# A change to a kernel

A Trainium2 kernel in raw Bass. Each change is traced through the code before it is run; then its result is given, and at the end why.

## The inputs

From the reference program:

~~~python
kernel_name = 'mk_audio_tower_d1_tok_audfeat512_r4_d92cd5'
~~~

The reference program's inputs, by name, type and shape:

~~~text
x: float32 [16, 750, 128]
L0_tok_W1: float32 [128, 512]
L0_tok_b1: float32 [512]
L0_tok_W2: float32 [512, 512]
L0_tok_b2: float32 [512]
L0_tok_W3: float32 [512, 1]
L0_tok_b3: float32 [1]
L0_attn_gamma: float32 [128]
L0_attn_beta: float32 [128]
L0_attn_wq1: float32 [512, 128]
L0_attn_wqd: float32 [512, 3]
L0_attn_wk1: float32 [512, 128]
L0_attn_wkd: float32 [512, 3]
L0_attn_wv1: float32 [512, 128]
L0_attn_wvd: float32 [512, 3]
L0_attn_wout: float32 [128, 512]
L0_ffn_gate_w: float32 [128, 16]
L0_ffn_w1: float32 [16, 128, 512]
L0_ffn_b1: float32 [16, 512]
L0_ffn_w2: float32 [16, 512, 128]
L0_ffn_b2: float32 [16, 128]
L0_ffn_sw1: float32 [128, 512]
L0_ffn_sb1: float32 [512]
L0_ffn_sw2: float32 [512, 128]
L0_ffn_sb2: float32 [128]
~~~

## The kernel

This version passes the check below. Parts that the changes do not touch are left out, as marked.

~~~python
import concourse.bass as bass
from concourse import mybir
from contextlib import ExitStack
F32 = mybir.dt.float32
F32R = mybir.dt.float32r
I32 = mybir.dt.int32
U32 = mybir.dt.uint32
BF16 = mybir.dt.bfloat16
ALU = mybir.AluOpType
ACT = mybir.ActivationFunctionType
AX_X = mybir.AxisListType.X
B, T, C = 16, 750, 128
N = T // 2
PT_ = 125
TT_, NT = T // PT_, N // PT_
D = 512
DC = D // 128
HEADS, DH = 8, 64
E = 16
TOK = B * N
CAP = TOK // E
NE = N + 1
# ... lines 23 to 28 stand in the diff
    if isinstance(value, int) and value <= 0:
        return
    eng.wait_ge(sem, value)
def wait_apart(eng, sem, value, passed):
    wait(eng, sem, value)
    if not isinstance(value, int):
        eng.sem_inc(passed, 1)
def cap(value, most):
    return min(value, most) if isinstance(value, int) else value
def valid(m):
    return not isinstance(m, int) or 0 <= m < B
def build(nc, x, tW1, tb1, tW2, tb2, tW3, tb3, gamma, beta, wq1, wqd, wk1, wkd, wv1, wvd, wout,
          gate_w, ew1, eb1, ew2, eb2, sw1, sb1, sw2, sb2, out):
    ctx = ExitStack()
    with ctx:
        ctx.enter_context(nc.allow_non_contiguous_dma(reason="short vectors, once"))
        def sb(name, shape, dt=F32):
            return ctx.enter_context(nc.sbuf_tensor(name, shape, dt))
        mid = ctx.enter_context(ExitStack())
        def sbm(name, shape, dt=F32):
            return mid.enter_context(nc.sbuf_tensor(name, shape, dt))
        def sem(name):
            return ctx.enter_context(nc.semaphore(name))
        z_dram = nc.dram_tensor("z_scratch", (2 * B, N), F32, kind="Internal").ap()
        table = nc.dram_tensor("token_table", (TOK, ROW), F32, kind="Internal").ap()
        table_b = table.rearrange("(b n) c -> b n c", n=N)
        bank = [ctx.enter_context(nc.psum_tensor(f"bank{i}", [128, 512], F32)) for i in range(8)]
        ident = sb("ident", [128, 128])
        gammac = sb("gammac", [128, 1])
        betac = sb("betac", [128, 1])
        sb1c = sb("sb1c", [128, DC])
        mhalf = sb("mhalf", [PT_, NT])
        probsT = sb("probsT", [128, 2 * N])
# ... lines 62 to 67 stand in the diff
        Hall = sb("Hall", [PT_, B, NT, C])
        sb2b = sb("sb2b", [PT_, C])
        SW2 = sb("SW2", [128, DC, 128])
        SW1 = sb("SW1", [128, D])
        qkd = sbm("qkd", [128, 2, DC, 3])
        vd = sbm("vd", [128, DC, 3])
        WQKT = sbm("WQKT", [128, 2, 2, D], F32R)
        WVT = sbm("WVT", [128, 2, D], F32R)
        WOT = sbm("WOT", [128, DC, 128])
        gate = sbm("gate", [128, E])
        nbias = sbm("nbias", [PT_, HEADS, N])
        grid0 = sbm("grid0", [PT_, N])
        grid1 = sbm("grid1", [PT_, N])
        csT = sbm("csT", [PT_, 2 * TT_, B])
        PASSES = ((0, 0), (0, 1), (1, 0))
        at = [0, DC * D, DC * D + 3 * D, DC * D + 4 * D]
        W2 = tTall[:, at[0]:at[1]].rearrange("p (k n) -> p k n", n=D)
        wraw = tTall[:, at[1]:at[2]].rearrange("p (n m d) -> p n m d", n=3, m=DC)
        woraw = tTall[:, at[2]:at[3]]
        out_rows = out.rearrange("b n c -> (b n) c")
        with ExitStack() as one:
            def sb_(name, shape, dt=F32):
                return one.enter_context(nc.sbuf_tensor(name, shape, dt))
            def sem(name):
                return one.enter_context(nc.semaphore(name))
            W1 = sb_("W1", [128, D])[:]
            W1hl = sb_("W1hl", [128, 2, D], F32R)
            W2hl = sb_("W2hl", [128, 2, DC, D], F32R)
            w3c = sb_("w3c", [128, DC])
            ones_k = sb_("ones_k", [128, 32])
            zacc = sb_("zacc", [128, 4, N])
            b1c = sb_("b1c", [128, DC])
            b2c = sb_("b2c", [128, DC])
            b3c = sb_("b3c", [B, 1])
            dist = sb_("dist", [PT_, N])
            zrow = sb_("zrow", [B, T])
            imp = sb_("imp", [B, T])
            isum = sb_("isum", [B, 2])
            ones_t = sb_("ones_t", [B, T])
            cs = sb_("cs", [B, T + 1])
            X = sb_("X", [PT_, 2, TT_, C])
# ... lines 109 to 113 left out
            diff = sb_("diff", [128, 128], I32)
# ... lines 115 to 122 left out
            s_sm = sem("s_same_expert_steps")
# ... lines 124 to 150 left out
            def _(sp):
# ... lines 152 to 156 left out
                sp.dma_start(b3c[:], tb3.rearrange("(o n) -> o n", o=1).broadcast_to([B, 1])).then_inc(s_w, 16)
                for n, w in enumerate((wq1, wk1, wv1)):
                    sp.dma_start(wraw[:, n], w.rearrange("(m p) d -> p m d", p=128)).then_inc(s_w2, 16)
                for n, w in enumerate((wqd, wkd)):
# ... lines 161 to 169 left out
                sp.dma_start(sb2b[:], sb2.rearrange("(o n) -> o n", o=1).broadcast_to([PT_, C])).then_inc(s_w2, 16)
# ... lines 171 to 190 left out
            def _(pool):
# ... lines 192 to 206 left out
                for h, slope in enumerate(slopes(HEADS)):
                    nc.gpsimd.tensor_scalar(nbias[:, h], dist[:], slope, None, ALU.mult).then_inc(s_pool, 1)
                    pool.wait_ge(s_pool, 9 + 2 * h)
                    nc.gpsimd.affine_select(out=nbias[:, h], in_=nbias[:, h], compare_op=ALU.is_ge, fill=MASKED,
                                            base=N - PT_, pattern=[[-1, N]], channel_multiplier=1).then_inc(s_pool, 1)
                nc.gpsimd.iota(diff[:], pattern=[[-1, 128]], base=128, channel_multiplier=1).then_inc(s_sm, 1)
                pool.wait_ge(s_sm, 3)
                nc.gpsimd.affine_select(out=before[:], in_=same[:], compare_op=ALU.is_gt, fill=0.0, base=0,
                                        pattern=[[1, 128]], channel_multiplier=-1).then_inc(s_bf, 1)
                pool.wait_ge(s_w2, 16 * OTHER_W)
                nc.gpsimd.tensor_scalar(qkd[:, 0], qkd[:, 0], -(DH ** -0.5), None, ALU.mult).then_inc(s_prep, 1)
            @block.tensor
            def _(pe):
                def layer1(g, p):
                    pe.wait_ge(s_xt, 2 * g + 2)
                    for m in range(DC):
                        wait(pe, s_g1, 4 * g + (m == DC - 1))
                        for n, (a, b) in enumerate(PASSES):
# ... lines 225 to 227 left out
                def layer2(g, p, ms):
                    pe.wait_ge(s_hs, 4 * g + 4)
                    for m in ms:
                        wait(pe, s_g2, 4 * g + m - 1)
                        for k in range(DC):
                            for n, (a, b) in enumerate(PASSES):
# ... lines 234 to 319 left out
            def _(dve):
# ... lines 321 to 347 left out
                    dve.wait_ge(s_setup, 4 + n)
                    nc.vector.tensor_tensor(W2hl[:, 1, :, half], W2[:, :, half], W2hl[:, 0, :, half],
                                            ALU.subtract).then_inc(s_ws, 1)
                dve.wait_ge(s_w2l, 16)
                split_w2(0)
                split_h(0, 0)
                dve.wait_ge(s_w, 16 * TOK_W)
                nc.vector.memset(ones_k[:], 1.0).then_inc(s_w3, 1)
                def weigh(g, s, i):
                    p = s % 2
                    for c in range(DC):
                        dve.wait_ge(s_g2, 4 * g + c + 1)
                        if c == 0:
                            wait(dve, s_z, i)
                            nc.vector.tensor_scalar(zacc[:, s], h2[:, p, 0], w3c[:, 0:1], None,
                                                    ALU.mult).then_inc(s_za, 1)
                        else:
                            dve.wait_ge(s_za, 4 * g + c)
                            nc.vector.scalar_tensor_tensor(out=zacc[:, s], in0=h2[:, p, c], scalar=w3c[:, c:c + 1],
                                                           in1=zacc[:, s], op0=ALU.mult, op1=ALU.add).then_inc(s_za, 1)
                def copy_z(i):
                    dve.wait_ge(s_z, i + 1)
                    wait(dve, s_zs, 16 * i)
                    nc.vector.tensor_copy(zsb[:], bank[6][:, :N]).then_inc(s_zc, 1)
                def two_batches(i):
                    for s in range(4):
                        g, p = 4 * i + s, s % 2
                        split_x(g + 1, 1 - p)
                        if isinstance(g, int) and g == 0:
                            split_w2(1)
                        if not isinstance(g, int) or g > 0:
                            weigh(g - 1, (s - 1) % 4, i if s else i - 1)
                        if s == 2 and not (isinstance(i, int) and i == 0):
                            copy_z(i - 1)
                        split_h(g + 1, 1 - p)
                two_batches(0)
                dve.wait_ge(s_sm, 1)
# ... lines 385 to 390 stand in the diff
                copy_z(B // 2 - 1)
                dve.wait_ge(s_sig, 1)
                nc.vector.tensor_scalar(imp[:], imp[:], TEMP, None, ALU.add).then_inc(s_zsum, 1)
                dve.wait_ge(s_zsum, 1)
                nc.vector.reduce_sum(isum[:, 0:1], imp[:], AX_X).then_inc(s_zsum, 1)
                dve.wait_ge(s_zsum, 2)
                nc.vector.reciprocal(isum[:, 1:2], isum[:, 0:1]).then_inc(s_zsum, 1)
                dve.wait_ge(s_zsum, 3)
                nc.vector.tensor_scalar(imp[:], imp[:], isum[:, 1:2], float(N), ALU.mult, ALU.mult).then_inc(s_zsum, 1)
                dve.wait_ge(s_zsum, 4)
                dve.wait_ge(s_pool, 8)
                nc.vector.tensor_tensor_scan(cs[:, 1:T + 1], ones_t[:], imp[:], 0.0, ALU.mult,
                                             ALU.add).then_inc(s_zsum, 1)
                dve.wait_ge(s_cp, 1)
                nc.vector.tensor_copy(csT[:].rearrange("p k b -> p (k b)"), bank[4][:PT_, :2 * TT_ * B])
        with ExitStack() as two:
            def sb_(name, shape, dt=F32):
                return two.enter_context(nc.sbuf_tensor(name, shape, dt))
            def sem(name):
                return two.enter_context(nc.semaphore(name))
            FIRST, LAST = -3, B + 1
            XPAD = N + 2
            XE = XPAD + 1
            SEG = (N, N + PT_, 0)
            LN = 7
            PW = 2 * N + 3
            TW = N + PT_
            X2 = sb_("X2", [PT_, 2, TT_, C])
            csb = sb_("csb", [PT_, 2 * TT_])
            cellmax = sb_("cellmax", [PT_, 2, N])
            overlap = sb_("overlap", [PT_, 2, N])
            Wt = sb_("Wt", [PT_, TT_, N])
            lnstat = sb_("lnstat", [PT_, NT, 6])
            lnmv = sb_("lnmv", [PT_, NT, 2])
            lnve = sb_("lnve", [PT_, NT])
            lnr = sb_("lnr", [PT_, NT])
            gstat = sb_("gstat", [PT_, NT, 6])
# ... lines 428 to 506 left out
            block = two.enter_context(nc.Block())
# ... lines 508 to 513 left out
            def _(sp):
                def body(b, u):
# ... lines 516 to 520 left out
                    if valid(m):
# ... lines 522 to 525 left out
                        sp.dma_start(probsT[m // 2 * E:(m // 2 + 1) * E, m % 2 * N:(m % 2 + 1) * N], pTs[:]
# ... lines 527 to 543 left out
            def _(pe):
# ... lines 545 to 556 left out
                def transpose_probs(b, c, q):
# ... lines 558 to 560 left out
                    for half, blocks in enumerate((((0, 0), (1, 0), (2, 0)), ((1, 1), (2, 1), (2, 2)))):
                        wait(pe, (s_pt0, s_pt1)[half], 2 * n + q)
                        for k, (i, j) in enumerate(blocks):
# ... lines 564 to 588 left out
                def project_qk(m, c, u):
                    pe.wait_ge(s_xt, m + 1)
                    for n, g in enumerate((G0, G1)):
# ... lines 592 to 599 left out
                        for n_, (a, x_) in enumerate(PASSES):
# ... lines 601 to 603 left out
                def project_v(m, c, u):
                    pe.wait_ge(s_qk, 8 * m + 2 * c + 1)
                    for n_, (a, x_) in enumerate(PASSES):
# ... lines 607 to 697 left out
                for n, (src, _) in enumerate(split_weights + [(woraw.rearrange("p (m d) -> p m d", m=DC), WOT)]):
# ... lines 699 to 703 left out
            def _(act):
                def exps(b, c, part):
                    n, r = 4 * b + c, c % 2
                    for k, (i, q) in enumerate(ORDER[part]):
                        w = (i + 1) * PT_
                        act.wait_ge(s_s, 6 * n + 2 * part + k + 1)
                        nc.scalar.activation(P[:, 2 * r + q, SEG[i]:SEG[i] + w], P[:, 2 * r + q, SEG[i]:SEG[i] + w],
                                             ACT.Exp, bias=nmax[:, 2 * r + q, i:i + 1], scale=-1.0,
                                             accum_out=psum_[:, r, i, q:q + 1]).then_inc(s_ex, 1)
                def copy_probs(b, c, q):
                    n, r = 4 * b + c, c % 2
                    wait(act, s_o, n - 1)
                    for half, w in enumerate((TW if q else N, TW)):
# ... lines 717 to 725 left out
                def body(b, u):
                    for h in range(HEADS):
# ... lines 728 to 777 left out
                        if isinstance(b, int) and (b, h) == (-2, 0):
                            for n, (_, dst) in enumerate(split_weights):
# ... lines 780 to 786 left out
            def _(pool):
# ... lines 788 to 792 left out
                def rsqrt(ve, r, mv, grow_, eps, s, n):
                    nc.gpsimd.tensor_scalar(ve[:], mv[:, :, 1], grow_, eps, ALU.mult, ALU.add).then_inc(s, 1)
                    pool.wait_ge(s, n + 1)
                    nc.gpsimd.tensor_tensor(r[:], ve[:], mhalf[:], ALU.pow).then_inc(s, 1)
                def ln_apply(dst, m, mv, r, s, n):
                    nc.gpsimd.tensor_tensor(dst[:, :, 0:C], Hall[:, m], mv[:, :, 0:1].broadcast_to([PT_, NT, C]),
                                            ALU.subtract).then_inc(s, 1)
                    pool.wait_ge(s, n + 3)
                    nc.gpsimd.tensor_tensor(dst[:, :, 0:C], dst[:, :, 0:C],
                                            r[:, :, None].broadcast_to([PT_, NT, C]), ALU.mult).then_inc(s, 1)
# ... lines 803 to 826 left out
            def _(dve):
# ... lines 828 to 833 left out
                def biased_max(b, c, part):
# ... lines 835 to 838 left out
                    for i, q in ORDER[part]:
                        w, at = (i + 1) * PT_, 0 if i else 2 * PT_
                        nc.vector.tensor_tensor_reduce(
                            out=P[:, 2 * r + q, SEG[i]:SEG[i] + w], in0=bS[q][:PT_, at:at + w],
                            in1=nbias[:, 2 * c + q, (2 - i) * PT_:N], scale=1.0, scalar=MASKED, op0=ALU.add,
                            op1=ALU.min, accum_out=nmax[:, 2 * r + q, i:i + 1]).then_inc(s_s, 1)
                def body(b, u):
                    for h in range(HEADS):
                        c, part = h // 2, h % 2
                        if isinstance(b, int) and (b, h) == (-2, 0):
                            for n, (_, dst) in enumerate(split_weights):
# ... lines 850 to 853 left out
                        if part == 1 and valid(m):
# ... lines 855 to 857 left out
                            nc.vector.tensor_tensor(OT[:, d].rearrange("p (t i) -> p t i", i=PT_),
                                                    bO[:, :N].rearrange("p (t i) -> p t i", i=PT_),
                                                    PT[:, d % 2, 1:4, N:TW], ALU.mult).then_inc(s_o, 1)
# ... lines 861 to 863 left out
                        if part == 1 and valid(m):
                            n = 4 * m + d
                            dve.wait_ge(s_vt0, n + 1)
                            nc.vector.scalar_tensor_tensor(out=tap1[:, 2], in0=G0[:, 1:N + 1], scalar=vd[:, d, 1:2],
                                                           in1=tap0[:, 2], op0=ALU.mult, op1=ALU.add
# ... lines 869 to 871 left out
                            nc.vector.scalar_tensor_tensor(out=VT[:], in0=G0[:, 2:N + 2], scalar=vd[:, d, 2:3],
                                                           in1=tap1[:, 2], op0=ALU.mult, op1=ALU.add
                                                           ).then_inc(s_vt, 1)
                        m, d = pair_before(b, c, 1)
                        if part == 0 and valid(m):
# ... lines 877 to 880 left out
                            nc.vector.tensor_copy(precw[:, d % 2], prec[:, d % 2, :, :, None].broadcast_to(
# ... lines 882 to 884 left out
                        if p in (0, 2, 4, 6) and valid(m):
                            for q in range(2):
# ... lines 887 to 889 left out
                                nc.vector.scalar_tensor_tensor(out=tap1[:, q], in0=ps[:, 1:N + 1],
                                                               scalar=qkd[:, q, d, 1:2], in1=tap0[:, q],
                                                               op0=ALU.mult, op1=ALU.add).then_inc(s_t1, 1)
                                dve.wait_ge(s_t1, n + 1)
                                wait(dve, s_sp, 8 * (m - 1) + 2 * d + 2)
                                nc.vector.scalar_tensor_tensor(out=QK[:, q, d], in0=ps[:, 2:N + 2],
                                                               scalar=qkd[:, q, d, 2:3], in1=tap1[:, q],
                                                               op0=ALU.mult, op1=ALU.add).then_inc(s_qk, 1)
                        if h == 0 and valid(b - 2):
                            m = b - 2
                            dve.wait_ge(s_le, m + 1)
                            nc.vector.reduce_sum(lsum[:], lg[:], AX_X).then_inc(s_lf, 1)
# ... lines 902 to 904 left out
                            nc.vector.tensor_tensor(row[:, :, C:ROW], lg[:],
                                                    lrec[:, :, None].broadcast_to([PT_, NT, E]),
                                                    ALU.mult).then_inc(s_lf, 1)
# ... lines 908 to 925 left out
                            nc.vector.tensor_tensor(xnThl[:, u, 1, 2:XPAD], xnT[:], xnThl[:, u, 0, 2:XPAD],
                                                    ALU.subtract).then_inc(s_xt, 1)
                        if h == 1 and valid(b - 2):
                            m = b - 2
                            dve.wait_ge(s_pp, m + 1)
                            wait(dve, s_ps, 16 * m)
                            nc.vector.tensor_copy(pTs[:], G1[:E, :N]).then_inc(s_pc, 1)
                        if h == 1 and valid(b + 3):
                            m = b + 3
                            wait(dve, s_wt, 6 * m)
                            nc.vector.tensor_copy(csb[:], csT[:, :, m]).then_inc(s_csb, 1)
                        if h == 3 and valid(b - 1):
                            m, base = b - 1, LN * (b - 1)
                            dve.wait_ge(s_wo, m + 1)
                            wait(dve, s_gp, 4 * m)
                            nc.vector.tensor_tensor(Hall[:, m], Hall[:, m],
                                                    G2[:PT_, :NT * C].rearrange("p (t c) -> p t c", c=C),
                                                    ALU.add).then_inc(s_g, 1)
                            wait_apart(dve, s_g, base + 1, s_on[0])
                            ln_stats(lambda t: Hall[:, m, t], gstat, gmv, s_g, base + 1)
                        if h == 7 and valid(b - 1):
                            m = b - 1
                            dve.wait_ge(s_lp, m + 1)
                            nc.vector.reduce_max(lmax[:], G1[:PT_, :NT * E].rearrange("p (t e) -> p t e", e=E),
                                                 AX_X).then_inc(s_lm, 1)
                            dve.wait_ge(s_lm, 2 * m + 1)
                            nc.vector.tensor_tensor(lg[:], G1[:PT_, :NT * E].rearrange("p (t e) -> p t e", e=E),
                                                    lmax[:, :, None].broadcast_to([PT_, NT, E]),
                                                    ALU.subtract).then_inc(s_lm, 1)
                bodies(dve, body)
        mid.close()
        EW1 = sb("EW1", [128, 2, D])
        EW2 = sb("EW2", [128, 2, DC, C])
        EB1 = sb("EB1", [128, 2, DC])
        EB2 = sb("EB2", [PT_, 2, C])
        with ExitStack() as three:
            def sb_(name, shape, dt=F32):
# ... lines 963 to 970 stand in the diff
            NSUB = 5
            SLOT = PT_ // NSUB
            NA = CAP // SLOT
            AW = 16
            COLS = TILES * PAIRS * E
            GE = 8
            NG = E // GE
            ROUND = 1.5 * 2.0 ** 23
            HALF = COLS // 2
            HOT_HALF = 3 + NA + SLOT
            HOT = 2 * HOT_HALF
            HOT_LISTS = HOT + NG + 1
# ... lines 983 to 994 stand in the diff
            ties = sb_("ties", [128, 2 * N])
            room = sb_("room", [128, 2])
            chosen = sb_("chosen", [128, 2 * N])
            place = sb_("place", [128, 2 * N])
            ones_r = sb_("ones_r", [128, 2 * N])
            quot = sb_("quot", [PT_, COLS])
            fa = sb_("fa", [PT_, COLS], BF16)
            fb = sb_("fb", [PT_, COLS], BF16)
            pidx = sb_("pidx", [PT_, 1])
            hotA = sb_("hotA", [PT_, COLS // GE, AW, GE], BF16)
            hotB = sb_("hotB", [PT_, SLOT, COLS], BF16)
            diagi = sb_("diagi", [128, GE], I32)
            diag = sb_("diag", [128, GE])
            picked = sb_("picked", [128, NG, SLOT, GE])
            lists = sb_("lists", [128, NG, SLOT])
            listT = sb_("listT", [SLOT, NG, AW, GE])
            spread = sb_("spread", [SLOT, 2 * PT_ - SLOT])
            slots = sb_("slots", [128, N])
            ends = sb_("ends", [128, TILES])
            passed = sb_("passed", [128, N])
            tile_of = sb_("tile_of", [128, E])
            ids = [[sb_(f"ids{r}_{k}", [PT_, 1], U32) for k in range(NT)] for r in range(RING)]
            tok = sb_("tok", [PT_, RING, NT, ROW])
            tokT = sb_("tokT", [128, 2, N])
            hE = sb_("hE", [128, 2, DC, N])
            score = sb_("score", [PT_, 2, NT])
            yE = sb_("yE", [PT_, 2, NT, C])
            CHOSEN_B, LIST_B, SMALL_B, IDX_B = (bank[0], bank[1]), (bank[3], bank[4]), bank[5], bank[1]
            SH_B, SY_B = (bank[6], bank[7]), bank[2]
            H_BANKS, TOK_B, Y_B = (0, 1, 3, 4), bank[5], (bank[2], bank[6])
            s_c = sem("s_pool_consts2")
            s_i = sem("s_dve_consts2")
            s_h = sem("s_shared_h_in_psum")
            s_hr = sem("s_shared_h_ready")
            s_y = sem("s_shared_y_in_psum")
            s_yc = sem("s_shared_y_copied")
            s_yr = sem("s_shared_sum_ready")
            s_out = [sem(f"s_shared_stored{u}") for u in range(RS)]
            s_hb = sem("s_shared_bias_added")
            s_n = sem("s_count_ready")
            s_tot = sem("s_total_in_psum")
            s_thr = sem("s_threshold_steps")
# ... lines 1037 to 1054 left out
            block = three.enter_context(nc.Block())
# ... lines 1056 to 1062 left out
            def load_expert(eng, e, u):
# ... lines 1064 to 1066 left out
                eng.dma_start(EB2[:, u], eb2[e].rearrange("(o n) -> o n", o=1).broadcast_to([PT_, C])
# ... lines 1068 to 1081 left out
            def _(pool):
# ... lines 1083 to 1094 left out
                def add_bias(b):
                    nc.gpsimd.tensor_tensor(Hall[:, b], Hall[:, b], sb2b[:, None, :].broadcast_to([PT_, NT, C]),
                                            ALU.add).then_inc(s_hb, 1)
                def add_shared(b):
                    pool.wait_ge(s_yc, b + 1)
                    pool.wait_ge(s_hb, b + 1)
                    nc.gpsimd.tensor_tensor(oS[:, b % RS], oS[:, b % RS], Hall[:, b], ALU.add).then_inc(s_yr, 1)
# ... lines 1102 to 1107 left out
                def scatter(e, r):
                    pool.wait_ge(s_ys, NT * (e + 1))
                    wait_apart(pool, s_sc, 16 * NT * e, s_on[1])
                    for k in range(NT):
                        nc.gpsimd.indirect_dma_start(
                            out=out_rows, out_offset=bass.IndirectOffsetOnAxis(ap=ids[r][k][:, 0:1], axis=0),
                            in_=yE[:, r % 2, k], in_offset=None, compute_op=ALU.add,
# ... lines 1115 to 1122 left out
                    add_shared(b)
                for b in range(B - RS, B):
                    pool.wait_ge(s_out[b % RS], 16 * (b // RS + 1))
                def turn(i):
                    for r in range(RING):
                        e = RING * i + r
                        scatter(e, r)
                        if exists(e + AHEAD):
                            gather(e + AHEAD, (r + AHEAD) % RING)
                turns(pool, turn)
                pool.wait_ge(s_sc, 16 * NT * E)
                for r in range(RING):
                    pool.wait_ge(s_ga[r], 16 * NT * (E // RING))
            @block.tensor
            def _(pe):
                def shared(n):
                    turn, q = n // 4, n % 4
                    if q < 2 and turn < B:
                        b = turn
                        for m in (2 * q, 2 * q + 1):
                            wait(pe, s_hr, 4 * b + m - 1)
                            nc.tensor.matmul(SH_B[m % 2][:, :N], SW1[:, m * 128:(m + 1) * 128],
                                             tTall[:, b * N:(b + 1) * N], start=True, stop=True).then_inc(s_h, 1)
                    if q >= 2 and turn > 0:
                        b = turn - 1
                        if q == 2:
                            pe.wait_ge(s_hr, 4 * b + 4)
                            wait(pe, s_yc, b)
                        for i in range(6 * (q - 2), 6 * (q - 1)):
                            t, k = i // DC, i % DC
                            last = nc.tensor.matmul(SY_B[:PT_, t * C:(t + 1) * C],
                                                    hS[:, b % 2, k, t * PT_:(t + 1) * PT_], SW2[:, k],
                                                    start=(k == 0), stop=(k == DC - 1))
                        if q == 3:
                            last.then_inc(s_y, 1)
                def shared_units(first, end):
                    for n in range(first, end):
# ... lines 1160 to 1167 stand in the diff
                pe.wait_ge(s_sel, 2)
                nc.tensor.matmul(SMALL_B[:, 2:3], same[:], cnt[:, 1:2], start=True, stop=True)
                nc.tensor.matmul(SMALL_B[:, 3:4], before[:], cnt[:, 2:3], start=True, stop=True).then_inc(s_m, 1)
                shared_units(done + 1, done + 4)
                pe.wait_ge(s_sel, 8)
                nc.tensor.matmul(SMALL_B[:, 4:5], before[:], place[:, 2 * N - 1:2 * N], start=True,
                                 stop=True).then_inc(s_m, 1)
                pe.wait_ge(s_sel, 9)
                for j in range(TILES):
                    last = nc.tensor.transpose(CHOSEN_B[j // 3][:PT_, (j % 3) * 128:(j % 3 + 1) * 128],
                                               chosen[:, j * PT_:(j + 1) * PT_], ident[:])
                last.then_inc(s_m, 1)
                shared_units(done + 4, done + 10)
                hotA2 = hotA[:].rearrange("p c a e -> p (c a e)")
                def collect(j, first, final):
                    for pair in range(PAIRS):
                        for g in range(NG):
                            c0 = j * PAIRS * E + pair * E + g * GE
                            last = nc.tensor.matmul(LIST_B[g][:, 0:SLOT * GE], hotA2[:, c0 * AW:(c0 + GE) * AW],
                                                    hotB[:, :, c0:c0 + GE], start=first and pair == 0,
                                                    stop=final and pair == PAIRS - 1)
                    return last
                pe.wait_ge(s_hot, HOT_HALF)
                pe.wait_ge(s_c, 3)
                for j in range(TILES // 2):
                    collect(j, j == 0, False)
                shared_units(done + 10, done + 13)
                pe.wait_ge(s_hot, HOT)
                for j in range(TILES // 2, TILES):
                    last = collect(j, False, j == TILES - 1)
                last.then_inc(s_m, 1)
                pe.wait_ge(s_hot, HOT_LISTS)
                for g in range(NG):
                    last = nc.tensor.transpose(SMALL_B[:SLOT, 8 + g * 128:8 + (g + 1) * 128], lists[:, g], ident[:])
# ... lines 1202 to 1208 stand in the diff
                    nc.tensor.matmul(IDX_B[:PT_, :NT * E], spread[:, at:at + PT_],
                                     listT[:, :, a:NA:NSUB].rearrange("b g k e -> b k g e"),
                                     start=(a == 0), stop=False)
                for k in range(NT):
                    last = nc.tensor.matmul(IDX_B[:PT_, k * E:(k + 1) * E], passed[:, k * PT_:(k + 1) * PT_],
                                            tile_of[:], start=False, stop=(k == NT - 1))
                last.then_inc(s_m, 1)
                shared_units(done + 13, UNITS)
                def transpose_tokens(e, r, turn):
                    pe.wait_ge(s_ga[r], 16 * NT * (turn + 1))
                    wait(pe, s_tc, e)
                    for k in range(NT):
                        last = nc.tensor.transpose(TOK_B[:, k * PT_:(k + 1) * PT_], tok[:, r, k, 0:C],
                                                   ident[:PT_, :PT_])
                    last.then_inc(s_tp, 1)
                def turn(i):
                    for r in range(RING):
                        e, u = RING * i + r, r % 2
                        pe.wait_ge(s_ew[u], 16 * 4 * (2 * i + r // 2 + 1))
                        pe.wait_ge(s_tc, e + 1)
                        for m in range(DC):
                            nc.tensor.matmul(bank[H_BANKS[m]][:, :N], EW1[:, u, m * 128:(m + 1) * 128], tokT[:, u],
                                             start=True, stop=True).then_inc(s_eh, 1)
                        if exists(e + 1):
                            transpose_tokens(e + 1, (r + 1) % RING, i + (r == RING - 1))
                        pe.wait_ge(s_ehr, 4 * e + 4)
                        wait(pe, s_yb, e - 1)
                        for t in range(NT):
                            for k in range(DC):
                                last = nc.tensor.matmul(Y_B[u][:PT_, t * C:(t + 1) * C],
                                                        hE[:, u, k, t * PT_:(t + 1) * PT_], EW2[:, u, k],
                                                        start=(k == 0), stop=(k == DC - 1))
                        last.then_inc(s_ey, 1)
                transpose_tokens(0, 0, 0)
                pe.wait_ge(s_idx, 1)
                pe.wait_ge(s_yc, B)
                turns(pe, turn)
            @block.scalar
            def _(act):
                def gelu_shared(b):
                    u = b % 2
                    for m in range(DC):
                        act.wait_ge(s_h, 4 * b + m + 1)
                        if m == 0:
                            wait(act, s_y, b - 1)
                        nc.scalar.activation(hS[:, u, m], SH_B[m % 2][:, :N], ACT.Gelu_apprx_tanh,
                                             bias=sb1c[:, m:m + 1]).then_inc(s_hr, 1)
                def copy_shared(b):
                    act.wait_ge(s_y, b + 1)
                    wait(act, s_out[b % RS], 16 * (b // RS))
                    nc.scalar.copy(oS[:, b % RS], SY_B[:PT_, :NT * C].rearrange("p (t c) -> p t c", c=C)
                                   ).then_inc(s_yc, 1)
                for b in range(B + 1):
                    if b < B:
                        gelu_shared(b)
                    if b > 0:
                        copy_shared(b - 1)
                def turn(i):
                    for r in range(RING):
                        e, u = RING * i + r, r % 2
                        for m in range(DC):
                            act.wait_ge(s_eh, 4 * e + m + 1)
                            nc.scalar.activation(hE[:, u, m], bank[H_BANKS[m]][:, :N], ACT.Gelu_apprx_tanh,
                                                 bias=EB1[:, u, m:m + 1]).then_inc(s_ehr, 1)
# ... lines 1273 to 1304 stand in the diff
                                        accum_out=cnt[:, 2:3]).then_inc(s_sel, 1)
                dve.wait_ge(s_sel, 2)
                dve.wait_ge(s_c, 1)
                nc.vector.tensor_tensor_scan(ties[:], ones_r[:], tied[:], 0.0, ALU.mult, ALU.add).then_inc(s_sel, 1)
                dve.wait_ge(s_m, 1)
                nc.vector.tensor_scalar(room[:, 0:1], SMALL_B[:, 2:3], -1.0, float(CAP), ALU.mult,
                                        ALU.add).then_inc(s_sel, 1)
                dve.wait_ge(s_sel, 4)
                nc.vector.tensor_tensor(room[:, 1:2], room[:, 0:1], SMALL_B[:, 3:4], ALU.subtract).then_inc(s_sel, 1)
                dve.wait_ge(s_sel, 5)
                nc.vector.scalar_tensor_tensor(out=ties[:], in0=ties[:], scalar=room[:, 1:2], in1=tied[:],
                                               op0=ALU.is_le, op1=ALU.mult).then_inc(s_sel, 1)
                dve.wait_ge(s_sel, 6)
                nc.vector.tensor_tensor(chosen[:], over[:], ties[:], ALU.add).then_inc(s_sel, 1)
                dve.wait_ge(s_sel, 7)
                nc.vector.tensor_tensor_scan(place[:], ones_r[:], chosen[:], 0.0, ALU.mult, ALU.add).then_inc(s_sel, 1)
                dve.wait_ge(s_sel, 8)
                dve.wait_ge(s_m, 2)
                nc.vector.scalar_tensor_tensor(out=chosen[:], in0=place[:], scalar=SMALL_B[:, 4:5], in1=chosen[:],
                                               op0=ALU.add, op1=ALU.mult).then_inc(s_sel, 1)
                nc.vector.tensor_scalar(ends[:], place[:, PT_ - 1::PT_], SMALL_B[:, 4:5], None,
                                        ALU.add).then_inc(s_end, 1)
                dve.wait_ge(s_m, 3)
                dve.wait_ge(s_c, 2)
                for n in range(2):
                    half = slice(n * HALF, (n + 1) * HALF)
                    nc.vector.tensor_scalar(quot[:, half], CHOSEN_B[n][:PT_, :HALF], 1.0 / SLOT,
                                            -(1.0 + SLOT // 2) / SLOT, ALU.mult, ALU.add).then_inc(s_hot, 1)
                    dve.wait_ge(s_hot, HOT_HALF * n + 1)
                    nc.vector.tensor_scalar(fa[:, half], quot[:, half], ROUND, -ROUND, ALU.add,
                                            ALU.add).then_inc(s_hot, 1)
                    dve.wait_ge(s_hot, HOT_HALF * n + 2)
                    nc.vector.scalar_tensor_tensor(out=fb[:, half], in0=fa[:, half], scalar=-float(SLOT),
                                                   in1=CHOSEN_B[n][:PT_, :HALF], op0=ALU.mult,
                                                   op1=ALU.add).then_inc(s_hot, 1)
                    for a in range(NA):
                        nc.vector.tensor_scalar(hotA[:, n * HALF // GE:(n + 1) * HALF // GE, a], fa[:, half].rearrange("p (c e) -> p c e", e=GE),
                                                float(a), pidx[:, 0:1], ALU.is_equal, ALU.mult).then_inc(s_hot, 1)
                    dve.wait_ge(s_hot, HOT_HALF * n + 3)
                    for b in range(SLOT):
                        nc.vector.tensor_scalar(hotB[:, b, half], fb[:, half], float(b + 1), None,
                                                ALU.is_equal).then_inc(s_hot, 1)
# ... lines 1347 to 1353 stand in the diff
                    if j == 0:
                        nc.vector.tensor_scalar(passed[:], slots[:], ends[:, 0:1], None, ALU.is_ge).then_inc(s_end, 1)
# ... lines 1356 to 1362 stand in the diff
                        "p (b e) -> p b e", e=GE), diag[:, None, :].broadcast_to([128, SLOT, GE]),
                        ALU.mult).then_inc(s_hot, 1)
                dve.wait_ge(s_hot, HOT_LISTS - 1)
                nc.vector.reduce_sum(lists[:].rearrange("p g b -> p (g b)"),
                                     picked[:].rearrange("p g b e -> p (g b) e"), AX_X).then_inc(s_hot, 1)
                dve.wait_ge(s_m, 5)
                nc.vector.tensor_copy(listT[:].rearrange("b g a e -> b (g a e)"), SMALL_B[:SLOT, 8:8 + E * AW]
                                      ).then_inc(s_hot, 1)
                dve.wait_ge(s_m, 6)
                nc.vector.tensor_copy(idx[:].rearrange("p e k -> p k e"), IDX_B[:PT_, :NT * E].rearrange(
                    "p (k e) -> p k e", e=E)).then_inc(s_idx, 1)
                def take_ids(e, r):
                    for k in range(NT):
                        last = nc.vector.tensor_copy(ids[r][k][:], idx[:, e, k:k + 1])
                    last.then_inc(s_id, 1)
                def take_tokens(e, r):
                    dve.wait_ge(s_tp, e + 1)
                    nc.vector.tensor_copy(tokT[:, r % 2], TOK_B[:, :N]).then_inc(s_tc, 1)
                    wait(dve, s_ys, NT * (e - 1))
                    nc.vector.tensor_copy(score[:, r % 2], tok[:, r, :, bass.ds(C + e, 1)].rearrange(
                        "p k o -> p (k o)")).then_inc(s_scr, 1)
                def turn(i):
                    for r in range(RING):
                        e, u = RING * i + r, r % 2
                        if exists(e + 1):
                            take_tokens(e + 1, (r + 1) % RING)
                        dve.wait_ge(s_ey, e + 1)
                        dve.wait_ge(s_scr, e + 1)
                        wait(dve, s_sc, 16 * NT * (e - 1))
                        nc.vector.tensor_tensor(yE[:, u], Y_B[u][:PT_, :NT * C].rearrange(
                            "p (t c) -> p t c", c=C), EB2[:, u, None, :].broadcast_to([PT_, NT, C]),
                            ALU.add).then_inc(s_yb, 1)
                        dve.wait_ge(s_yb, e + 1)
                        for k in range(NT):
                            nc.vector.tensor_scalar(yE[:, u, k], yE[:, u, k], score[:, u, k:k + 1], None,
                                                    ALU.mult).then_inc(s_ys, 1)
                        if exists(e + AHEAD):
                            wait(dve, s_sc, 16 * NT * e)
# ... lines 1401 to 1411 left out
def kernel(**inputs):
# ... lines 1413 to 1422 left out
    for i, (shape, dtype) in enumerate(_OUTS):
# ... lines 1424 to 1429 left out
~~~

## The check

Each version is built for the chip and then run in the instruction-level simulator with its race detector on. The run must end, and the outputs must be finite and agree with the reference within bounds. A version can fail by a data race, a semaphore race, a deadlock, NaN or inf, wrong values, a read of memory that it has not written, or a refusal by the build. The simulator fills memory that was never written with NaN and refuses most reads of bytes that still belong to an earlier tile.

## Change 1, to the kernel above

~~~diff
--- before.py
+++ after.py
@@ -23,6 +23,7 @@
 ROW = C + E
 TEMP, EPS = 1e-5, 1e-5
 MASKED = 3.4028234663852886e38
+BITS = 30
 def slopes(heads):
     return [2.0 ** (-8.0 * (h + 1) / heads) for h in range(heads)]
 def wait(eng, sem, value):
@@ -62,6 +63,7 @@
         idx = sb("idx", [PT_, E, NT], U32)
         thr = sb("thr", [128, 1], I32)
         cnt = sb("cnt", [128, 4])
+        tries = sb("tries", [128, BITS // 2, 3], I32)
         same = sb("same", [128, 128])
         before = sb("before", [128, 128])
         tTall = sb("tTall", [128, TOK])
@@ -385,6 +387,9 @@
                 nc.vector.tensor_scalar(diff[:], diff[:], E - 1, None, ALU.bitwise_and).then_inc(s_sm, 1)
                 dve.wait_ge(s_sm, 2)
                 nc.vector.tensor_scalar(same[:], diff[:], 0.0, None, ALU.is_equal).then_inc(s_sm, 1)
+                for n in range(BITS // 2):
+                    for k in range(3):
+                        nc.vector.memset(tries[:, n, k:k + 1], (k + 1) << (BITS - 2 - 2 * n)).then_inc(s_sm, 1)
                 with dve.Fori(1, B // 2) as i:
                     two_batches(i)
                 weigh(2 * B - 1, 3, B // 2 - 1)
@@ -963,8 +968,7 @@
                 return three.enter_context(nc.sbuf_tensor(name, shape, dt))
             def sem(name):
                 return three.enter_context(nc.semaphore(name))
-            TOPBIT = 29
-            STEPS = TOPBIT + 1
+            STEPS = BITS // 2
             RS = 3
             TILES = T // PT_
             PAIRS = B // 2
@@ -983,12 +987,12 @@
             AHEAD = 3
             RING = 4
             UNITS = 4 * (B + 1)
-            STEP_UNITS = [(k + 1) * 46 // STEPS for k in range(STEPS)]
+            STEP_UNITS = [(k + 1) * 45 // STEPS for k in range(STEPS)]
             SHARED_BEFORE = 13
             hS = sb_("hS", [128, 2, DC, N])
             oS = sb_("oS", [PT_, RS, NT, C])
-            step = sb_("step", [128, 2], I32)
-            cand = sb_("cand", [128, 1], I32)
+            reached = sb_("reached", [128, 3])
+            cand = sb_("cand", [128, 3], I32)
             grow = sb_("grow", [128, 1], I32)
             over = sb_("over", [128, 2 * N])
             tied = sb_("tied", [128, 2 * N])
@@ -1160,8 +1164,8 @@
                         shared(n)
                 done = 0
                 for k in range(STEPS):
-                    pe.wait_ge(s_n, k + 1)
-                    nc.tensor.matmul(SMALL_B[:, 0:1], same[:], cnt[:, 0:1], start=True, stop=True).then_inc(s_tot, 1)
+                    pe.wait_ge(s_n, 3 * k + 3)
+                    nc.tensor.matmul(SMALL_B[:, 8:11], same[:], cnt[:, 0:3], start=True, stop=True).then_inc(s_tot, 1)
                     shared_units(done, STEP_UNITS[k])
                     done = STEP_UNITS[k]
                 shared_units(done, done + 1)
@@ -1202,7 +1206,7 @@
                 last.then_inc(s_m, 1)
                 pe.wait_ge(s_hot, HOT_LISTS + 1)
                 pe.wait_ge(s_c, 7)
-                pe.wait_ge(s_i, 3)
+                pe.wait_ge(s_i, 4)
                 pe.wait_ge(s_end, TILES + 1)
                 for a in range(NSUB):
                     at = PT_ - SLOT - a * SLOT
@@ -1273,32 +1277,31 @@
                 turns(act, turn)
             @block.vector
             def _(dve):
-                def count(n):
-                    nc.vector.tensor_scalar(over[:], probsT[:], cand[:, 0:1].bitcast(F32), 0.0, ALU.is_ge, ALU.add,
-                                            accum_out=cnt[:, 0:1]).then_inc(s_n, 1)
-                def decide(n, k):
+                def count():
+                    for k in range(3):
+                        nc.vector.tensor_scalar(over[:], probsT[:], cand[:, k:k + 1].bitcast(F32), 0.0, ALU.is_ge,
+                                                ALU.add, accum_out=cnt[:, k:k + 1]).then_inc(s_n, 1)
+                def decide(n):
                     dve.wait_ge(s_tot, n + 1)
-                    nc.vector.scalar_tensor_tensor(out=grow[:], in0=SMALL_B[:, 0:1], scalar=float(CAP),
-                                                   in1=step[:, k:k + 1], op0=ALU.is_ge, op1=ALU.mult).then_inc(s_thr, 1)
+                    nc.vector.tensor_scalar(reached[:], SMALL_B[:, 8:11], float(CAP), float(1 << (BITS - 2 - 2 * n)),
+                                            ALU.is_ge, ALU.mult).then_inc(s_thr, 1)
                     dve.wait_ge(s_thr, 4 * n + 1)
-                    nc.vector.scalar_tensor_tensor(out=cand[:], in0=grow[:], scalar=thr[:, 0:1],
-                                                   in1=step[:, 1 - k:2 - k], op0=ALU.bitwise_or,
-                                                   op1=ALU.bitwise_or).then_inc(s_thr, 1)
+                    nc.vector.reduce_sum(grow[:], reached[:], AX_X).then_inc(s_thr, 1)
+                    dve.wait_ge(s_thr, 4 * n + 2)
                     if n < STEPS - 1:
-                        dve.wait_ge(s_thr, 4 * n + 2)
-                        count(n + 1)
+                        nc.vector.scalar_tensor_tensor(out=cand[:], in0=tries[:, n + 1], scalar=thr[:, 0:1],
+                                                       in1=grow[:, 0:1].broadcast_to([128, 3]), op0=ALU.bitwise_or,
+                                                       op1=ALU.bitwise_or).then_inc(s_thr, 1)
+                        dve.wait_ge(s_thr, 4 * n + 3)
+                        count()
                     nc.vector.tensor_tensor(thr[:], thr[:], grow[:], ALU.bitwise_or).then_inc(s_thr, 1)
-                    nc.vector.tensor_scalar(step[:, k:k + 1], step[:, 1 - k:2 - k], 1, None,
-                                            ALU.logical_shift_right).then_inc(s_thr, 1)
-                    dve.wait_ge(s_thr, 4 * n + 4)
+                    dve.wait_ge(s_thr, 4 * n + (4 if n < STEPS - 1 else 3))
                 nc.vector.memset(thr[:], 0).then_inc(s_i, 1)
-                nc.vector.memset(cand[:], 1 << TOPBIT).then_inc(s_i, 1)
-                nc.vector.memset(step[:, 0:1], 1 << TOPBIT).then_inc(s_i, 1)
-                nc.vector.memset(step[:, 1:2], 1 << (TOPBIT - 1)).then_inc(s_i, 1)
-                dve.wait_ge(s_i, 4)
-                count(0)
+                nc.vector.tensor_copy(cand[:], tries[:, 0]).then_inc(s_i, 1)
+                dve.wait_ge(s_i, 2)
+                count()
                 for n in range(STEPS):
-                    decide(n, n % 2)
+                    decide(n)
                 nc.vector.tensor_scalar(over[:], probsT[:], thr[:, 0:1].bitcast(F32), 0.0, ALU.is_gt, ALU.add,
                                         accum_out=cnt[:, 1:2]).then_inc(s_sel, 1)
                 nc.vector.tensor_scalar(tied[:], probsT[:], thr[:, 0:1].bitcast(F32), 0.0, ALU.is_equal, ALU.add,
@@ -1347,7 +1350,7 @@
                 dve.wait_ge(s_c, 5)
                 nc.vector.tensor_scalar(diagi[:], diagi[:], GE - 1, None, ALU.bitwise_and).then_inc(s_i, 1)
                 nc.vector.tensor_scalar(tile_of[:], same[:, 0:E], float(PT_), None, ALU.mult).then_inc(s_i, 1)
-                dve.wait_ge(s_i, 5)
+                dve.wait_ge(s_i, 3)
                 nc.vector.tensor_scalar(diag[:], diagi[:], 0.0, None, ALU.is_equal).then_inc(s_i, 1)
                 for j in range(TILES):
                     dve.wait_ge(s_end, j + 1)
@@ -1356,7 +1359,7 @@
                     else:
                         nc.vector.scalar_tensor_tensor(out=passed[:], in0=slots[:], scalar=ends[:, j:j + 1],
                                                        in1=passed[:], op0=ALU.is_ge, op1=ALU.add).then_inc(s_end, 1)
-                dve.wait_ge(s_i, 7)
+                dve.wait_ge(s_i, 5)
                 dve.wait_ge(s_m, 4)
                 for g in range(NG):
                     nc.vector.tensor_tensor(picked[:, g], LIST_B[g][:, :SLOT * GE].rearrange(
~~~

### Trace

1. Hunks in diff order.
   - `BITS = 30` is added.
   - Persistent `tries` [128, 15, 3] I32 is added.
   - Phase one, vector queue: 45 memsets into `tries`, each incrementing `s_sm`.
   - `STEPS` becomes 15 (was 30).
   - `STEP_UNITS` uses 45; `step` goes, `reached` [128, 3] F32 comes, `cand` grows to [128, 3].
   - PE: wait `s_n >= 3k+3`; matmul into `SMALL_B[:, 8:11]` from `cnt[:, 0:3]`.
   - PE: wait on `s_i` goes from 3 to 4.
   - Vector: `count`, `decide` and the setup are rewritten over `s_n`, `s_thr`, `s_i`.
   - Vector: `s_i` waits go 5 to 3 and 7 to 5.

2. `tries` values: `(k + 1) << (BITS - 2 - 2 * n)`. n=0 gives 1, 2, 3 times 2^28; n=7 gives shift 14; n=14 gives shift 0. The largest is 805306368, two significant bits, so it is exact even through fp32. Bits 29 down to 0 are covered, the same range as the old `TOPBIT = 29`. All 45 elements are written, each once.

3. Do the memsets disturb `s_sm`? The increments are iota (1), `bitwise_and` (2), `is_equal` (3), then memsets 4 to 48. The pool's `wait_ge(s_sm, 3)` needs `same`. The memsets sit behind the `is_equal` on the same queue, and the Trainium skill's PSUM page states that VectorE's queue is strict FIFO. A memset could stand in for the third increment only by finishing before the `is_equal`. No later printed wait on `s_sm` needs an exact count. The vector waits at 1 and 2 precede the memsets. Closed.

4. Is `tries` visible in phase three? Its first reader is `tensor_copy(cand[:], tries[:, 0])`, two `nc.Block()` regions later. It is allocated with `sb` on the outer stack, so no phase reuses its bytes. On the same engine, `two_batches`, `weigh` and the `dve.wait_ge(s_sig, 1)` chain lie in between.

5. Space: `tries` is 180 bytes a partition, `reached` 12, `cand` 8 more, `step` 8 fewer. Phase three's printed tensors come to about 67 KB persistent and 136 KB local, around 203,000 of about 212,800 bytes, so it fits. Phases one and two have left-out allocations; their totals cannot be formed, and the growth there is only 180 bytes.

6. Setup: `memset(thr)` takes `s_i` to 1, the copy into `cand` takes it to 2, and `wait_ge(s_i, 2)` covers both. Later `bitwise_and` on `diagi` makes 3, `tile_of` 4, `diag` 5. The wait before `diag` is 3, which covers `diagi`. The wait before `picked` is 5, which covers `diag`. PE needs `tile_of` and waits for 4. All agree.

7. `count()` first trip: three `tensor_scalar` instructions write `cnt` columns 0, 1, 2 and take `s_n` to 3. PE at k=0 waits for 3, at k=7 for 24, at k=14 for 45. `count` runs once in setup and once in each of decide(0) to decide(13): 15 × 3 = 45. No deadlock.

8. Do the three writes of `over[:]` with no wait between them race? It is write after write on one engine. The results are never read: the later `is_gt` pass rewrites `over` before `chosen` reads it, after `s_tot`. The Trainium skill's VectorE page warns of unsynchronised read-after-write on one engine. Here no instruction reads what its neighbour wrote, the accumulator columns are distinct, and the FIFO keeps the writes in sequence. Whether the detector objects to such a pair is not shown by any printed line. This stays the residual risk.

9. PE's read of `cnt[:, 0:3]` against the next `count`: `decide(n)` starts with `wait_ge(s_tot, n + 1)`, incremented by that matmul. After decide(14) the `is_gt` and `is_equal` passes overwrite `cnt` columns 1 and 2, and decide(14) waited for `s_tot >= 15`. Closed by that wait.

10. PSUM: `SMALL_B` is bank 5. The matmul for k+1 waits for `s_n >= 3k+6`, issued by DVE after `wait_ge(s_thr, 4n+3)`, so the read into `reached` is done. Shared units use banks 6, 7 and 2. Columns 8:11 are reused by the transposes at `8 + g * 128`, long after, behind `s_hot`. `start=True` clears bits in the bank, but no group is open there at that time. Each matmul has `stop=True` as well. No collision follows.

11. `s_thr` in decide(n): `reached` 4n+1, `grow` 4n+2, `cand` 4n+3, `thr` 4n+4. Waits stand at 4n+1 before the reduce, 4n+2 before `cand`, 4n+3 before `count`, 4n+4 at the end. For n=0 these are 1, 2, 3, 4; for n=7, 29 to 32. For n=14 there is no `cand`: 57, 58, then `thr` at 59, and the final wait is 4·14+3 = 59. No count is missed.

12. Hazards inside decide: `cand` reads the old `thr` and the new `grow`; `thr` is changed afterwards, behind the 4n+3 wait. `grow` is rewritten in the next step after the 4n+4 wait. `cand` is rewritten only after `s_tot`, which needs all three counts that read it.

13. Arithmetic: counts fall as the candidate rises, so reached candidates form a prefix of 1, 2, 3. The sum of `reached` is 0 to 3 times 2^shift, hence exactly the two new bits. At most 3 × 2^28, the sum is exact in fp32 and converts exactly to I32 `grow`. Next `cand` = `tries[n+1] | thr | grow`: disjoint bits, on raw I32. The result equals the old binary search. The largest `thr` is 0x3FFFFFFF, a finite float below 2.

14. Operand legality: `reached` takes one PSUM input and two immediates. `reduce_sum` goes from [128, 3] F32 to [128, 1] I32; the skill says VectorE computes in fp32 and converts. It does not say whether a builder check objects to an integer output of a sum, and no printed line does. `grow[:, 0:1].broadcast_to([128, 3])` matches `cand`; `thr[:, 0:1]` is a same-dtype pointer scalar. The F32 bitcast of `cand[:, k:k+1]` is 4-byte aligned. The matmul is F32 by F32, 3 columns.

15. Shared units: `STEP_UNITS` is 3, 6, ..., 45. Then 45–46, 46–49, 49–55, 55–58, 58–68, where `UNITS` is 4·17 = 68. Each unit is issued exactly once.

16. Removed names: `step` and `TOPBIT` appear in no remaining printed line, and `decide(n)` matches its one caller.

17. Weighing: semaphore counts, PSUM order and the arithmetic all close. The riskiest new access is the triple unordered write of `over`, kept in sequence by VectorE's FIFO and read by nobody before it is rewritten behind `s_tot`. The I32 sum output comes second. The forecast is a pass.

Verdict before the run: it passes the check (chance of passing: 80 in 100).

### Result

The version was refused by the build.

~~~text
ValueError: Not accumulating in float32! This might be a precision bug. Fix or silence `with nc.allow_low_precision(reason=...):`
  line 1429, in kernel: build(nc, *args)
  line 1278, in build: @block.vector
  line 1304, in _: decide(n)
  line 1289, in decide: nc.vector.reduce_sum(grow[:], reached[:], AX_X).then_inc(s_thr, 1)
~~~

## Trying a fix

Step 14 of the trace left this open: `reduce_sum(grow[:], reached[:], AX_X)` sums F32 `reached` into `grow`, which is I32, and the message `Not accumulating in float32!` refuses that output. The sum needs an F32 destination, then an ordered conversion into `grow`.

~~~diff
--- before.py
+++ after.py
@@ -992,5 +992,5 @@
             hS = sb_("hS", [128, 2, DC, N])
             oS = sb_("oS", [PT_, RS, NT, C])
-            reached = sb_("reached", [128, 3])
+            reached = sb_("reached", [128, 4])
             cand = sb_("cand", [128, 3], I32)
             grow = sb_("grow", [128, 1], I32)
@@ -1284,17 +1284,19 @@
                 def decide(n):
                     dve.wait_ge(s_tot, n + 1)
-                    nc.vector.tensor_scalar(reached[:], SMALL_B[:, 8:11], float(CAP), float(1 << (BITS - 2 - 2 * n)),
-                                            ALU.is_ge, ALU.mult).then_inc(s_thr, 1)
-                    dve.wait_ge(s_thr, 4 * n + 1)
-                    nc.vector.reduce_sum(grow[:], reached[:], AX_X).then_inc(s_thr, 1)
-                    dve.wait_ge(s_thr, 4 * n + 2)
+                    nc.vector.tensor_scalar(reached[:, 0:3], SMALL_B[:, 8:11], float(CAP),
+                                            float(1 << (BITS - 2 - 2 * n)), ALU.is_ge, ALU.mult).then_inc(s_thr, 1)
+                    dve.wait_ge(s_thr, 5 * n + 1)
+                    nc.vector.reduce_sum(reached[:, 3:4], reached[:, 0:3], AX_X).then_inc(s_thr, 1)
+                    dve.wait_ge(s_thr, 5 * n + 2)
+                    nc.vector.tensor_copy(grow[:], reached[:, 3:4]).then_inc(s_thr, 1)
+                    dve.wait_ge(s_thr, 5 * n + 3)
                     if n < STEPS - 1:
                         nc.vector.scalar_tensor_tensor(out=cand[:], in0=tries[:, n + 1], scalar=thr[:, 0:1],
                                                        in1=grow[:, 0:1].broadcast_to([128, 3]), op0=ALU.bitwise_or,
                                                        op1=ALU.bitwise_or).then_inc(s_thr, 1)
-                        dve.wait_ge(s_thr, 4 * n + 3)
+                        dve.wait_ge(s_thr, 5 * n + 4)
                         count()
                     nc.vector.tensor_tensor(thr[:], thr[:], grow[:], ALU.bitwise_or).then_inc(s_thr, 1)
-                    dve.wait_ge(s_thr, 4 * n + (4 if n < STEPS - 1 else 3))
+                    dve.wait_ge(s_thr, 5 * n + (5 if n < STEPS - 1 else 4))
                 nc.vector.memset(thr[:], 0).then_inc(s_i, 1)
                 nc.vector.tensor_copy(cand[:], tries[:, 0]).then_inc(s_i, 1)
~~~

The sum now lands in F32 column 3 of `reached`, and `tensor_copy` converts a multiple of a power of two, at most 3 × 2^28, exactly into `grow`. Each step raises `s_thr` by 5, the last by 4; the waits follow, ending at 74. `reached` grows by 4 bytes a partition. What the refusal may have hidden is an objection to the three writes of `over` with no wait between them. A pass is likelier. Chance of passing: 83 in 100.

The patched version failed with a data race.

~~~text
RaceCondition: Single-core race (core 0)
WRITE(over) without proper synchronization with prior op WRITE(over) which is DVE instruction #2194, but this WRITE is only synchronized with DVE instructions through #2193.
Prior Instruction I-14274 : DVE TensorScalarPtr wait:S[s_dve_consts2]>=2 out=[dt.float32@over_set:[[750, 128], [1, 750]], dt.float32@cnt_set:[[4, 128], [1, 1]]] in=[dt.float32@probsT_set:[[750, 128], [1, 750]], dt.float32@cand_set:[[3, 128], [1, 1]], 0] op0=AluOpType.is_ge reverse0=False op1=AluOpType.add reverse1=False apply_transpose=False is_tensor_scalar_addr=False is_scalar_tensor_tensor=False is_tensor_tensor_scan=False negate_second_output=False  update:S[s_count_ready]++1
[cut]
~~~

### A second try, on top of the first

The first fault is gone: the build accepts the F32 sum, and a race that the refusal hid now shows. The message, cut at its end, names two writes of `over`: the prior op is DVE instruction #2194, waiting for `s_dve_consts2` at 2 and raising `s_count_ready`, and the later write is synchronised only through #2193. That is the `k = 0` pass of the first `count()`. Change 1 loops three `tensor_scalar` instructions into `over[:]` with no wait between them; before it, each trip wrote `over` once, and `s_tot` parted the trips. Each later pass needs a wait on its predecessor's `s_n` increment. After trip `n` and pass `k - 1` that count is `3 * n + k`, so `count` must take `n`. Waiting inside the loop covers all 15 trips.

~~~diff
--- before.py
+++ after.py
@@ -1278,6 +1278,8 @@
             @block.vector
             def _(dve):
-                def count():
+                def count(n):
                     for k in range(3):
+                        if k > 0:
+                            dve.wait_ge(s_n, 3 * n + k)
                         nc.vector.tensor_scalar(over[:], probsT[:], cand[:, k:k + 1].bitcast(F32), 0.0, ALU.is_ge,
                                                 ALU.add, accum_out=cnt[:, k:k + 1]).then_inc(s_n, 1)
@@ -1296,5 +1298,5 @@
                                                        op1=ALU.bitwise_or).then_inc(s_thr, 1)
                         dve.wait_ge(s_thr, 5 * n + 4)
-                        count()
+                        count(n + 1)
                     nc.vector.tensor_tensor(thr[:], thr[:], grow[:], ALU.bitwise_or).then_inc(s_thr, 1)
                     dve.wait_ge(s_thr, 5 * n + (5 if n < STEPS - 1 else 4))
@@ -1302,5 +1304,5 @@
                 nc.vector.tensor_copy(cand[:], tries[:, 0]).then_inc(s_i, 1)
                 dve.wait_ge(s_i, 2)
-                count()
+                count(0)
                 for n in range(STEPS):
                     decide(n)
~~~

In trip 0 the waits are 1 and 2, in trip 14 they are 43 and 44, each reached by the pass just before. Between trips, `s_tot` follows a matmul that waited for all three counts, so the first pass is ordered too. No increment is added, so PE's waits `3 * k + 3` stand. The other writes in `decide` already have waits or separate columns. A later fault, such as a refused operand form, remains possible but less likely. Chance of passing: 87 in 100.

The patched version passed the check.

The run confirms both patches together: the F32 sum with its conversion builds, and the waits inside `count` end the race. It was not run on a chip. The waits order the three writes of `over` for the detector. No instruction reads `over` between them and the `cnt` columns are distinct, so no value that is used depends on these waits. "The sum needs an F32 destination" is too strong: the message also names `nc.allow_low_precision` as a way to silence it. "Each later pass needs a wait" is too strong: a distinct output tile for each pass leaves no repeated write to order. No other printed place needs mending.

## Why change 1 failed

A `reduce_sum` whose output is not float32 is refused by the build unless it stands under `nc.allow_low_precision`; the rule comes from the message. Before the change `grow` came from a `scalar_tensor_tensor`, so this rule was not in play, and the `reduce_sum` outputs whose declarations are printed, `isum` and `lists`, are F32 tiles. The build stops at the first `decide`, before any program exists.

The second rule comes from the run of the first patch: a VectorE write that repeats the bytes of an earlier VectorE write needs synchronisation with it, also when nobody reads the bytes between them. Queue order alone is not accepted. Before the change, the wait on `s_tot` stood between two count passes.

On a chip. The build refuses this version, so no program exists and nothing reaches a chip.

The trace in hindsight. Step 14 went wrong. It reached the exact instruction, "`reduce_sum` goes from [128, 3] F32 to [128, 1] I32", raised the builder's check, and then let it go because "no printed line does" object. The check's list of failures itself names "a refusal by the build", so this was an open way to fail; the rule itself stands in no line printed before the run. Step 13's argument that the sum is exact holds, but a check on the output dtype does not weigh the values.

Step 8 asked the right question about `over` and rightly kept it as a risk, and the run of the first patch answered it: the detector objects. That nobody reads the flags holds, but it does not excuse the pair. Step 17 ranked this risk first, and both it and the sum proved to be faults; its forecast of a pass rested on VectorE's FIFO, which the detector does not take as synchronisation between two such writes. The patched version waits between them. Step 5's totals were stated without being added up on the page.

To carry over. When a change adds a `reduce_sum`, compare the output tile's dtype with float32 and look for `allow_low_precision` around it; exact values do not satisfy the builder's check. When it turns one VectorE write into several that write the same bytes, look for a wait between them, even though one engine makes them all and even if nobody reads the bytes. VectorE writes of distinct bytes, like the 45 memsets of `tries`, need none between them.
